# A change to a kernel

A Trainium2 kernel in raw Bass. Each change is traced through the code before it is run; then its result is given, and at the end why.

## The inputs

The reference program's inputs, by name, type and shape:

~~~text
x: float32 [128, 64, 768]
adj: bool [128, 64, 64]
L0_gnn_Wq: float32 [768, 768]
L0_gnn_bq: float32 [768]
L0_gnn_Wk: float32 [768, 768]
L0_gnn_bk: float32 [768]
L0_gnn_Wv: float32 [768, 768]
L0_gnn_bv: float32 [768]
L0_gnn_Wf: float32 [768, 768]
L0_gnn_bf: float32 [768]
L1_gnn_W: float32 [12, 768, 64]
L1_gnn_b: float32 [64]
L1_gnn_w_src: float32 [12, 64, 1]
L1_gnn_w_dst: float32 [12, 64, 1]
L1_gnn_H_w: float32 [768, 768]
L1_gnn_H_b: float32 [768]
~~~

## The kernel

This version passes the check below. Parts that the changes do not touch are left out, as marked.

~~~python
from contextlib import ExitStack
import concourse.bass as bass
import numpy as np
from concourse import mybir
F32 = mybir.dt.float32
F16 = mybir.dt.float16
BF16 = mybir.dt.bfloat16
U32 = mybir.dt.uint32
U8 = mybir.dt.uint8
ALU = mybir.AluOpType
ACT = mybir.ActivationFunctionType
AX_X = mybir.AxisListType.X
AX_XY = mybir.AxisListType.XY
MAX_OVER_PARTITIONS = bass.bass_isa.ReduceOp.max
P = 128
# ... lines 16 to 20 left out
DMA = 16
# ... lines 22 to 29 left out
WQ, WK, WV, WF, WL, WG = range(6)
BY_LARGEST = (WL,)
# ... lines 32 to 46 left out
def build_two_layer_gnn(nc, x, adj, wq, bq, wk, bk, wv, bv, wf, bf, wl, b1, w_src, w_dst, wg, bg, out):
    G, N, C = x.shape
    KT = C // P
# ... lines 50 to 54 left out
    assert 2 * N == P and KT == H0 and E1 == N
# ... lines 56 to 58 left out
    with ExitStack() as ctx:
        def sb(name, shape, dt=F32):
            return ctx.enter_context(nc.sbuf_tensor(name, shape, dt))
        def sem(name):
            return ctx.enter_context(nc.semaphore(name))
        pair_att = [ctx.enter_context(nc.psum_tensor(f"pair_att{t}", [P, 1024], F32)) for t in range(2)]
        pair_prj = [ctx.enter_context(nc.psum_tensor(f"pair_prj{t}", [P, 1024], F32)) for t in range(2)]
        w_hi = sb("w_hi", [P, 6, KT, C], F16)
        w_lo = sb("w_lo", [P, 6, KT, C], F16)
        bf_row = sb("bf_row", [P, C])
        h_hi = sb("h_hi", [P, T, C], F16)
        bv_col = sb("bv_col", [P, KT])
# ... lines 71 to 74 left out
        bq_col = sb("bq_col", [P, KT])
        bk_col = sb("bk_col", [P, KT])
# ... lines 77 to 90 left out
        to_true = sb("to_true", [P, 1])
# ... lines 92 to 97 left out
        w_undo = sb("w_undo", [P, 8])
# ... lines 99 to 116 left out
        arena = sb("arena", [P, 23 * C + 2 * N])
        def units(first, n):
            return arena[:, first * C:(first + n) * C]
        def tiles(first):
            return units(first, T).rearrange("p (t c) -> p t c", t=T)
        def split(first, shape, **k):
            v = units(first, 2).bitcast(F16)
# ... lines 124 to 127 left out
        ht1_hi, ht1_lo = split(9, "p (k n) -> p k n", k=KT)
# ... lines 129 to 131 left out
        ht0_hi, ht0_lo = split(17, "p (k n) -> p k n", k=KT)
        qt = units(19, 2).rearrange("p (k n) -> p k n", k=KT)
        ct_hi, ct_lo = split(19, "p (t k n) -> p t k n", t=T, k=KT)
        past_qt = 21 * C + N
        kt = arena[:, past_qt:past_qt + 2 * C].rearrange("p (k n) -> p k n", k=KT)
        p0_place = sb("p0_place", [P, C])
        p0 = p0_place[:].rearrange("p (h n) -> p h n", h=T * H0)
        p1_place = sb("p1_place", [P, T * C])
        p1 = p1_place[:].rearrange("p (t a n) -> p t a n", t=T, a=H1)
        vals_hi, vals_lo = [p1_place[:, n * C:(n + 1) * C].bitcast(F16).rearrange("p (t c) -> p t c", t=T)
                            for n in range(2)]
        def halves(place, first, **k):
            return [place[:, first + n * C:first + (n + 1) * C].bitcast(F16).rearrange("p (a n) -> p a n", **k)
                    for n in range(2)]
        pt0 = halves(arena, past_qt, a=T * H0)
        pt1 = [halves(arena, 7 * C, a=H1), halves(p1_place, 0, a=H1)]
        GAPS = H1 + 1
        SPREAD = (GAPS + H1) * N
        def spread(first):
            return [arena[:, first + n * SPREAD // 2:first + (n + 1) * SPREAD // 2].bitcast(F16) for n in range(2)]
        e0 = spread(19 * C)
        e1 = spread(past_qt)
        def blocks(e):
            return e[:, N:].rearrange("p (a z n) -> p a z n", a=H1, z=2)[:, :, 0, :]
        def gaps_in(flat):
            return flat.rearrange("p (s u n) -> p s u n", s=2, u=GAPS + H1)[:, :, 0:GAPS + H1:2, :]
        def gaps(first):
            return gaps_in(arena[:, first:first + SPREAD].bitcast(F16))
        h_lo = rows.rearrange("p t c -> p (t c)").bitcast(F16).rearrange("p (t s c) -> p t s c", t=T, s=2)[:, :, 0, :]
        h_hi_full = h_hi[:].rearrange("p t c -> p (t c)").bitcast(F32)
# ... lines 162 to 168 stand in the diff
        end_e1 = [end_flat[:, n * SPREAD:(n + 1) * SPREAD] for n in range(2)]
        end_pt1 = halves(arena, 17 * C, a=H1)
        end_gate = spent[1][:, 3 * C:5 * C].rearrange("p (t c) -> p t c", t=T)
        end_p = [[v.rearrange("p a n -> p (a n)")[:, 0:C].rearrange("p (a n) -> p a n", a=H1) for v in pt]
                 for pt in (pt1[0], end_pt1)]
        def is_end(g):
            return isinstance(g, int) and g >= GROUPS - 2
        def end_units(n, first):
            return [spent[n][:, u * C:(u + 1) * C] for u in range(first, first + 3)]
        def scratch(t, g):
            if is_end(g):
                return end_units(0, 3 * t) if g == GROUPS - 2 else end_units(1, 6 + 3 * t)
            return s1, s2, s3
        def tanh_scratch(t, g):
            if isinstance(g, int) and g == GROUPS - 1:
                return end_units(0, 6 + 3 * t)
            return s1, s2, s3
        def held(g):
# ... lines 187 to 193 left out
        def context_of(t, g):
            return pair_att[t][:, 512 * g:512 * g + H0 * N].rearrange("p (k n) -> p k n", k=KT)
        LANDED = 2 * T * DMA
        logit_rhs = [s.bitcast(BF16)[:, 0:C] for s in (s2, s3)]
        staging = [s.rearrange("p (k n) -> p k n", k=KT)
# ... lines 199 to 201 left out
        weight_loaded = [[sem(f"weight_loaded{m}_{half}") for half in range(2)] for m in range(6)]
# ... lines 203 to 211 left out
        weight_ready = sem("weight_ready")
# ... lines 213 to 228 left out
        first_lo = sem("first_lo")
# ... lines 230 to 250 left out
        q_psum = sem("q_psum")
        q_ready = sem("q_ready")
        k_psum = sem("k_psum")
        k_ready = sem("k_ready")
# ... lines 255 to 309 left out
        max1_ready = sem("max1_ready")
        shifted1 = sem("shifted1")
        exp1_ready = sem("exp1_ready")
        sum1_ready = sem("sum1_ready")
        rinv1_ready = sem("rinv1_ready")
        rinv1_scaled = sem("rinv1_scaled")
        o_psum = sem("o_psum")
        o_norm = sem("o_norm")
        o_biased = sem("o_biased")
        o_min = sem("o_min")
        h_again = sem("h_again")
        o_exp = sem("o_exp")
        elu_ready = sem("elu_ready")
        diff_ready = sem("diff_ready")
        gated = sem("gated")
        y_ready = sem("y_ready")
        block = ctx.enter_context(nc.Block())
        def columns(half):
# ... lines 328 to 334 stand in the diff
        def made_ready(m, half):
            return LOW_ORDER.index((m, half)) + 1
        def chunk(c):
            return slice(c * P, (c + 1) * P)
        def steps(eng, one):
            def flags(i):
                return [0 <= g < GROUPS for g in (i, i - 1, i - 2, i + 1)]
            for i in (0, 1):
                one(i, *flags(i))
            with eng.Fori(2, GROUPS - 1) as i:
                one(i, True, True, True, True)
            for i in range(GROUPS - 1, GROUPS + 2):
                one(i, *flags(i))
        @block.sync
        def _(sp):
            weights = [wq, wk, wv, wf, wl, wg]
            def load_weight(m):
                w = weights[m].rearrange("(k p) n -> p k n", p=P)
                for half in range(2):
                    sp.dma_start(staging[m][:, :, columns(half)], w[:, :, columns(half)])\
                        .then_inc(weight_loaded[m][half], DMA)
            sp.dma_start(rows[:, 0, :], x_g[0, :, 0, :]).then_inc(rows_early, DMA)
            sp.dma_start(rows[:, 1, :], x_g[0, :, 1, :]).then_inc(rows_loaded, DMA)
            load_weight(WQ)
            sp.dma_start(bv_row, bv.partition_broadcast(P)).then_inc(bv_loaded, DMA)
            for dst, src in ((bq_col, bq), (bk_col, bk)):
                sp.dma_start(dst[:], src).then_inc(columns_loaded, DMA)
            with nc.allow_non_contiguous_dma(reason="one column of 768 values"):
                sp.dma_start(bv_col[:], bv.rearrange("(k p) -> p k", p=P)).then_inc(bv_loaded, DMA)
            load_weight(WK)
            load_weight(WV)
            sp.dma_start(adj_u8[:], adj_g[0]).then_inc(adj_loaded, DMA)
            load_weight(WF)
            sp.dma_start(bf_row[:], bf.partition_broadcast(P)).then_inc(bf_loaded, DMA)
            sp.wait_ge(t_first, 2)
            sp.dma_start(rows, x_g[1]).then_inc(rows_loaded, DMA)
            sp.dma_start(x1, x_g[0]).then_inc(x1_loaded, DMA)
            sp.wait_ge(weight_ready, made_ready(WK, 1))
            load_weight(WG)
            for dst, src in ((bg_row[:], bg), (b1_row[:], b1)):
                sp.dma_start(dst, src.partition_broadcast(P)).then_inc(const_loaded, DMA)
            for dst, src in ((src_row, w_src), (dst_row, w_dst)):
                sp.dma_start(dst[:], src.rearrange("a e o -> (a e o)").partition_broadcast(P)).then_inc(const_loaded, DMA)
            sp.wait_ge(weight_ready, made_ready(WQ, 1))
            load_weight(WL)
            def transpose_rows(n, part, ht, g):
                after_held(sp, transposes_held, (hi_made, lo_made)[part][n], 2 * g + 2 if n else 2 * g)
                for t in range(T):
                    sp.dma_start_transpose(ht[:, :, t * P:(t + 1) * P], (h_hi, h_lo)[part][:, t, :])\
                        .then_inc(ht_landed[n], DMA)
            def transpose_blocks(pt, e, landed):
                for g in range(2):
                    r = slice(N * g, N * g + N)
                    sp.dma_start_transpose(pt[:, :, r], e[r, (1 - g) * N:(1 - g) * N + 2 * C]).then_inc(landed, DMA)
            def one(i, now, mid, last, nxt):
                j, p = i - 1, i - 2
                first = isinstance(i, int) and i == 0
                tail, final = mid and not now, last and not mid
                def first_probabilities(g, zeroed):
# ... lines 394 to 403 left out
                def store(g, t):
                    after_alone(sp, eye_made, y_ready, 2 * g + t + 1)
                    sp.dma_start(out_g[g, :, t, :], held(g)[:, t, :]).then_inc(out_stored, DMA)
# ... lines 407 to 416 left out
                def load_adjacency():
                    after_alone(sp, eye_made, not_adj_made, i)
                    sp.dma_start(adj_u8[:], adj_g[i]).then_inc(adj_loaded, DMA)
# ... lines 420 to 425 left out
                if mid:
                    if isinstance(j, int) and j == 0:
                        sp.wait_ge(weight_ready, made_ready(WG, 1))
# ... lines 429 to 437 left out
                if now and not first and not second:
                    load_adjacency()
                if nxt and not first:
                    after_alone(sp, eye_made, ht_landed[1], LANDED * (j + 1))
                    sp.dma_start(rows, x_g[i + 1]).then_inc(rows_loaded, DMA)
# ... lines 443 to 445 left out
                if now and mid:
                    after_alone(sp, eye_made, full_made[1], 2 * j + 2)
                    after_alone(sp, eye_made, kept, j + 1)
                    sp.dma_start(x1, x_g[i]).then_inc(x1_loaded, DMA)
                if now and not first:
# ... lines 451 to 456 left out
                    after_held(sp, transposes_held, v_psum, 2 * i + 2)
                    transpose_rows(0, 0, ht0_hi, i + 1)
                    transpose_rows(0, 1, ht0_lo, i + 1)
                if mid:
                    first_probabilities(j, j + 1)
            steps(sp, one)
            sp.wait_ge(out_stored, 2 * DMA * GROUPS)
        @block.tensor
        def _(pe):
            def weight(m, k, part):
                return (w_hi, w_lo)[part][:, m, k, :]
            WIDE_FIRST, NARROW_FIRST = ((0, 512), (512, C)), ((512, C), (0, 512))
            def project_rows(m, lhs, t, pair, done, between=None, pieces=WIDE_FIRST):
                for lo, hi in pieces:
                    for k in range(KT):
                        for n, (a, b) in enumerate(((0, 0), (0, 1), (1, 0))):
                            mm = nc.tensor.matmul(pair[:, lo:hi], lhs(a, k), weight(m, k, b)[:, lo:hi],
                                                  start=(k == 0 and n == 0), stop=(k == KT - 1 and n == 2))
# ... lines 475 to 486 stand in the diff
                for c in range(3):
                    o = (3 * half + c) * P
                    for k in range(KT):
                        for n, (a, b) in enumerate(((0, 0), (0, 1), (1, 0))):
                            mm = nc.tensor.matmul(pair[:, c * 256:(c + 1) * 256], weight(m, k, a)[:, o:o + P],
                                                  (ht0_hi, ht0_lo)[b][:, k, :],
                                                  start=(k == 0 and n == 0), stop=(k == KT - 1 and n == 2))
                mm.then_inc(done, 1)
            def transpose_rows(t, done):
                for k in range(KT):
                    mm = nc.tensor.transpose(pair_prj[t][:, k * P:(k + 1) * P], rows[:, t, k * P:(k + 1) * P], ident[:])
                mm.then_inc(done, 1)
            def attend1(t, g):
                for a in range(H1):
                    c = slice(a * E1, (a + 1) * E1)
                    pt1_hi, pt1_lo = pt1_of(t, g)
                    parts = ((pt1_hi, h1v_hi), (pt1_hi, h1v_lo), (pt1_lo, h1v_hi))
                    for n, (pt, hv) in enumerate(parts):
                        mm = nc.tensor.matmul(pair_att[t][:, c], pt[:, a, :], hv[:, t, c], start=(n == 0), stop=(n == 2))
                mm.then_inc(o_psum, 1)
            def bias_of_values():
                pe.wait_ge(bv_split, 2)
                pe.wait_ge(v_ready, 2)
                pe.wait_ge(weight_ready, made_ready(WF, 1))
                for lo, hi in ((0, 512), (512, C)):
                    for k in range(KT):
                        for n, (a, b) in enumerate(((0, 0), (0, 1), (1, 0))):
                            mm = nc.tensor.matmul(pair_prj[1][:, lo:hi], (bv_hi, bv_lo)[a][:, k, :],
                                                  weight(WF, k, b)[:, lo:hi],
                                                  start=(k == 0 and n == 0), stop=(k == KT - 1 and n == 2))
                mm.then_inc(bv_psum, 1)
# ... lines 518 to 521 left out
            def one(i, now, mid, last, nxt):
                j, p = i - 1, i - 2
                first = isinstance(i, int) and i == 0
                first_mid = isinstance(i, int) and i == 1
                tail, final = mid and not now, last and not mid
                def end_transpose(t):
                    pe.wait_ge(end_full, t + 1)
                    for k in range(KT):
                        mm = nc.tensor.transpose(pair_prj[t][:, k * P:(k + 1) * P], rows[:, t, k * P:(k + 1) * P],
                                                 ident[:])
                    mm.then_inc(end_turned, 1)
                def project_h(t, between=None):
                    if tail:
                        pe.wait_ge(end_lo, t + 1)
                    else:
                        pe.wait_ge(ht_landed[1], LANDED * (j + 1))
                    if now:
                        pe.wait_ge(v_ready, 2 * i + t + 1)
                    project_rows(WL, lambda a, k: (ht1_hi, ht1_lo)[a][:, k, t * P:(t + 1) * P], t,
                                 pair_prj[t], h_psum, between)
                def turn_probabilities():
                    pe.wait_ge(p0_ready, 1)
                    for a in range(T * H0):
                        for g in range(2):
                            r = slice(g * N, (g + 1) * N)
                            mm = nc.tensor.matmul(pair_att[0][r, a * N:(a + 1) * N], p0[r, a, :], ident[r, r], start=True,
                                                  stop=True)
# ... lines 549 to 554 stand in the diff
                                 pair_prj[t], v_psum, between, WIDE_FIRST if between is None else NARROW_FIRST)
                def attend(t):
                    if t == 0:
                        pe.wait_ge(h_ready, 2 * p + 2)
                    pe.wait_ge(pt1_hi_landed[t], GRAPHS * (p + 1))
                    pe.wait_ge(pt1_lo_landed[t], GRAPHS * (p + 1))
                    attend1(t, p)
                def scores():
                    pe.wait_ge(k_ready, 2 * i + 2)
                    for t in range(T):
                        if last:
                            pe.wait_ge(o_norm, 2 * p + t + 1)
                        else:
                            after(pe, ct_ready, 2 * i - 1 + t)
                        for h in range(H0):
                            for g in range(2):
                                nodes = slice(t * P + g * N, t * P + (g + 1) * N)
                                mm = nc.tensor.matmul(pair_att[t][g * N:(g + 1) * N, h * N:(h + 1) * N],
                                                      qt[:, h, nodes], kt[:, h, nodes], start=True, stop=True)
                        mm.then_inc(s_psum, 1)
                def context(t):
                    pe.wait_ge(v_ready, 2 * i + t + 1)
                    if first:
# ... lines 578 to 582 left out
                    for h in range(H0):
                        for n, (v, pt) in enumerate(parts0):
                            for g in range(2):
                                r = slice(g * N, (g + 1) * N)
                                mm = nc.tensor.matmul(pair_att[t][:, 512 * g + h * N:512 * g + (h + 1) * N],
                                                      v[r, t, h * P:(h + 1) * P], pt[r, t * H0 + h, r],
                                                      start=(n == 0), stop=(n == 2))
                    mm.then_inc(ct_psum, 1)
                def project_gate(t, between=None):
                    if first_mid:
                        pe.wait_ge(weight_ready, made_ready(WG, 1))
                    pe.wait_ge(h_ready, 2 * j + t + 1)
                    project_rows(WG, lambda a, k: (ht1_hi, ht1_lo)[a][:, k, t * P:(t + 1) * P], t,
                                 pair_prj[t], g_psum, between, WIDE_FIRST if between is None else NARROW_FIRST)
                def logit_operands():
# ... lines 598 to 601 left out
                    for t in range(T):
                        mm = nc.tensor.matmul(pair_prj[0][:, 512 + t * N:512 + (t + 1) * N],
                                              dst_terms[:, t, :], node_eye[:], start=True, stop=True)
                    mm.then_inc(rhs_psum, 1)
                    for t in range(T):
                        mm = nc.tensor.matmul(pair_prj[0][:, t * P:(t + 1) * P],
                                              parts_place[:, t * 2 * PARTS1:t * 2 * PARTS1 + P], ident_bf[:],
                                              start=True, stop=True)
                    mm.then_inc(lhs_psum, 1)
                def logits():
                    for t in range(T):
                        pe.wait_ge(logit_lhs_ready, j + 1)
                        pe.wait_ge(logit_rhs_ready, 2 * j + t + 1)
                        if now:
# ... lines 616 to 618 left out
                        for lo, hi in ((0, 512), (512, C)):
                            mm = nc.tensor.matmul(pair_att[t][:, lo:hi], logit_lhs[:, t, :],
                                                  logit_rhs[t][:, lo:hi], start=True, stop=True)
                        mm.then_inc(z_psum, 1)
# ... lines 623 to 629 left out
                def end_logits(t):
                    pe.wait_ge(logit_lhs_ready, j + t + 1)
                    pe.wait_ge(logit_rhs_ready, 2 * j + t + 1)
                    for lo, hi in ((0, 512), (512, C)):
                        mm = nc.tensor.matmul(pair_att[t][:, lo:hi], logit_lhs[:, t, :], logit_rhs[t][:, lo:hi],
                                              start=True, stop=True)
                    mm.then_inc(z_psum, 1)
                def end_turn(t):
                    pe.wait_ge(exp1_ready, 2 * j + t + 1)
                    for a in range(H1):
                        for g in range(2):
                            r = slice(g * N, (g + 1) * N)
                            mm = nc.tensor.matmul(pair_att[t][r, a * N:(a + 1) * N], p1[r, t, a, :], ident[r, r],
                                                  start=True, stop=True)
                    mm.then_inc(end_turned, 1)
                def end_attend(t):
# ... lines 646 to 648 left out
                    for a in range(H1):
                        c = slice(a * E1, (a + 1) * E1)
                        for n, (pt, hv) in enumerate(((hi, h1v_hi), (hi, h1v_lo), (lo, h1v_hi))):
                            for g in range(2):
                                r = slice(g * N, (g + 1) * N)
                                mm = nc.tensor.matmul(pair_att[t][r, c], pt[r, a, :], hv[r, t, c], start=(n == 0),
                                                      stop=(n == 2))
                    mm.then_inc(o_psum, 1)
                def project_output(t):
                    pe.wait_ge(ct_ready, 2 * i + t + 1)
                    if first and t == 1:
# ... lines 660 to 663 left out
                    elif mid:
# ... lines 665 to 667 left out
                    project_rows(WF, lambda a, k: (ct_hi, ct_lo)[a][:, t, k, :], t, pair_prj[t], f_psum)
                if tail:
                    end_transpose(0)
                    attend(0)
                    project_h(0, between=lambda: end_transpose(1))
                    attend(1)
                    project_h(1)
                    end_operands(0)
                    project_gate(0, between=lambda: end_logits(0))
                    end_operands(1)
                    project_gate(1, between=lambda: end_logits(1))
                    end_turn(0)
                    end_turn(1)
                    return
                if final:
                    end_attend(0)
                    end_attend(1)
                    return
# ... lines 686 to 693 stand in the diff
                        pe.wait_ge(ht_landed[0], LANDED * i)
                        after(pe, x1_ready, 2 * i - 1)
                        project_columns(WQ, 0, pair_prj[0], q_psum)
                        after(pe, x1_ready, 2 * i)
# ... lines 698 to 714 stand in the diff
                    scores()
                    project_v(0)
                    project_v(1, between=turn_probabilities)
                elif now:
                    project_v(0)
                    scores()
                    project_v(1)
                if mid:
                    if first_mid:
                        pe.wait_ge(weight_ready, made_ready(WL, 1))
                    project_h(0)
                    project_h(1)
                    project_gate(0)
                if now:
                    context(0)
                    context(1)
                if first:
                    bias_of_values()
# ... lines 733 to 735 left out
                if now:
# ... lines 737 to 740 left out
        def _(dve):
# ... lines 742 to 746 left out
            def col(tensor, n):
                return tensor[:, n:n + 1]
# ... lines 749 to 751 left out
            def largest(m, half):
                dve.wait_ge(weight_loaded[m][half], DMA)
                nc.vector.tensor_reduce(w_top[:, m, half:half + 1], staging[m][:, :, columns(half)], AX_XY, ALU.max,
                                        apply_absolute_value=True).then_inc(weight_top[m], 1)
            def scale_weight(m):
                dve.wait_ge(weight_all, m + 1)
                scale(nc.vector.tensor_tensor(col(w_pow, m), w_all[:, m, 0:1], w_all[:, m, 1:2],
                                              ALU.max if m in BY_LARGEST else ALU.add))
                power_of_two(col(w_pow, m), col(w_pow, m))
                scale(nc.vector.reciprocal(col(w_rec, m), col(w_pow, m)))
                nc.vector.tensor_scalar(col(w_scale, m), col(w_rec, m), W_TOP, None, ALU.mult).then_inc(weight_scaled, 1)
                undo = 1.0 / W_TOP if m == WF else 1.0 / (W_TOP * HN)
                scale(nc.vector.tensor_scalar(col(w_undo, m), col(w_pow, m), undo, None, ALU.mult))
                if m == WL:
                    scale(nc.vector.tensor_scalar(col(w_undo, 7), col(w_undo, WL), 1.0 / (HV * P_TOP), None, ALU.mult))
            def split_bias_of_values():
                dve.wait_ge(bv_loaded, 2 * DMA)
                scale(nc.vector.tensor_reduce(col(w_pow, 6), bv_row, AX_X, ALU.max, apply_absolute_value=True))
                power_of_two(col(w_pow, 6), col(w_pow, 6))
                scale(nc.vector.reciprocal(col(w_rec, 6), col(w_pow, 6)))
                scale(nc.vector.tensor_scalar(col(bv_scale, 0), col(w_rec, 6), B_TOP, None, ALU.mult))
                scale(nc.vector.tensor_scalar(col(bv_scale, 1), col(w_pow, 6), 1.0 / B_TOP, None, ALU.mult))
                across = bv_col[:].unsqueeze(2).broadcast_to([P, KT, P])
                nc.vector.tensor_scalar(bv_hi, across, col(bv_scale, 0), None, ALU.mult).then_inc(bv_split, 1)
                dve.wait_ge(bv_split, 1)
                nc.vector.scalar_tensor_tensor(bv_lo, across, col(bv_scale, 0), bv_hi, ALU.mult,
                                               ALU.subtract).then_inc(bv_split, 1)
            def undo_with_values():
                scale(nc.vector.tensor_tensor(col(w_undo, 6), col(w_undo, WF), col(bv_scale, 1), ALU.mult))
                scale(nc.vector.tensor_scalar(col(w_pow, 7), col(w_pow, WV), 1.0 / (VS * W_TOP * HN), None, ALU.mult))
                scale(nc.vector.tensor_tensor(col(w_undo, WF), col(w_undo, WF), col(w_pow, 7), ALU.mult))
            def low_weight(m, half):
                dve.wait_ge(weight_hi, made_high(m, half))
                nc.vector.scalar_tensor_tensor(w_lo[:, m, :, columns(half)], staging[m][:, :, columns(half)],
                                               col(w_scale, m), w_hi[:, m, :, columns(half)],
                                               ALU.mult, ALU.subtract).then_inc(weight_ready, 1)
# ... lines 788 to 824 left out
            def biased_columns(half, pair, dst, bias, undo, ready):
                nc.vector.scalar_tensor_tensor(
                    dst[:, 3 * half:3 * half + 3, :], pair[:, 0:C].rearrange("p (c n) -> p c n", c=3), undo,
                    bias[:, 3 * half:3 * half + 3].unsqueeze(2).broadcast_to([P, 3, 2 * P]),
                    ALU.mult, ALU.add).then_inc(ready, 1)
            def p1_low(t, g):
# ... lines 831 to 833 left out
                elif not is_end(g):
                    dve.wait_ge(pt1_lo_landed[0], GRAPHS * (g + 1))
                elif g == GROUPS - 1:
# ... lines 837 to 840 left out
            def sum_and_invert(t, g):
# ... lines 842 to 847 left out
                nc.vector.tensor_scalar(rinv1[:, t, :], rinv1[:, t, :], col(w_undo, 7), None, ALU.mult)\
# ... lines 849 to 902 left out
            dve.wait_ge(rows_early, DMA)
            first_variance(0)
            dve.wait_ge(rows_loaded, DMA)
# ... lines 906 to 908 left out
            largest(WQ, 1)
            split_bias_of_values()
            scale_weight(WQ)
            dve.wait_ge(first_hi, 1)
            nc.vector.tensor_tensor(ht0_lo, ht_first, ht0_hi, ALU.subtract).then_inc(first_lo, 1)
            largest(WK, 1)
            dve.wait_ge(columns_loaded, 2 * DMA)
            def one(i, now, mid, last, nxt):
                j, p = i - 1, i - 2
                first = isinstance(i, int) and i == 0
                tail, final = mid and not now, last and not mid
                def h_low(t):
                    dve.wait_ge(th_ready, 2 * j + t + 1)
                    nc.vector.scalar_tensor_tensor(h1v_lo[:, t, :], pair_prj[t][:, 0:C], HV, h1v_hi[:, t, :],
# ... lines 923 to 928 left out
                def low_values(t):
                    dve.wait_ge(v_hi_ready, 2 * i + t + 1)
                    nc.vector.scalar_tensor_tensor(vals_lo[:, t, :], pair_prj[t][:, 0:C], VS, vals_hi[:, t, :],
                                                   ALU.mult, ALU.subtract).then_inc(v_ready, 1)
                def scaled_scores():
                    dve.wait_ge(adj_loaded, DMA * (i + 1))
# ... lines 935 to 978 left out
                def h_low(t):
                    dve.wait_ge(h_hi_ready, 2 * j + t + 1)
                    nc.vector.scalar_tensor_tensor(h1v_lo[:, t, :], pair_prj[t][:, 0:C], HV, h1v_hi[:, t, :],
                                                   ALU.mult, ALU.subtract).then_inc(h_ready, 1)
                def context_low(t):
                    dve.wait_ge(ct_hi_ready, 2 * i + t + 1)
                    for g in range(2):
                        lo = nc.vector.scalar_tensor_tensor(ct_lo[:, t, :, g * N:(g + 1) * N], context_of(t, g), 1.0 / P_TOP,
                                                            ct_hi[:, t, :, g * N:(g + 1) * N], ALU.mult, ALU.subtract)
                    lo.then_inc(ct_ready, 1)
                def keep_x1(t):
                    dve.wait_ge(bf_added, 2 * i + t + 1)
                    dve.wait_ge(f_psum, 2 * i + t + 1)
                    nc.vector.scalar_tensor_tensor(x1[:, t, :], pair_prj[t][:, 0:C], col(w_undo, WF), x1[:, t, :],
                                                   ALU.mult, ALU.add).then_inc(x1_ready, 1)
                def gate_argument(t):
                    dve.wait_ge(g_psum, 2 * j + t + 1)
                    nc.vector.scalar_tensor_tensor(gate_of(j)[:, t, :], pair_prj[t][:, 0:C], col(w_undo, WG),
# ... lines 997 to 1011 left out
                def spread_over_heads(t):
                    dve.wait_ge(rhs_psum, j + 1)
                    nc.vector.tensor_tensor(
                        logit_rhs[t].rearrange("p (a n) -> p a n", a=H1),
                        pair_prj[0][:, 512 + t * N:512 + (t + 1) * N].unsqueeze(1).broadcast_to([P, H1, N]),
# ... lines 1017 to 1054 left out
                                              neg_l1[:].unsqueeze(2).broadcast_to([P, H1, N])).then_inc(masked1, 1)
                def end_probabilities_low(t):
                    dve.wait_ge(end_hi, T + t + 1)
                    hi, lo = end_p[t]
                    nc.vector.scalar_tensor_tensor(lo, heads1(pair_att[t][:, 0:C]), P_TOP, hi, ALU.mult, ALU.subtract)\
                        .then_inc(end_lo, 1)
                def shift1(t):
                    n = 2 * j + t + 1
                    dve.wait_ge(masked1, n)
                    nc.vector.tensor_reduce(max1[:, t, :], p1[:, t], AX_X, ALU.max).then_inc(max1_ready, 1)
                    dve.wait_ge(max1_ready, n)
                    nc.vector.tensor_tensor(p1[:, t], p1[:, t], max1[:, t, :].unsqueeze(2).broadcast_to([P, H1, N]),
                                            ALU.subtract).then_inc(shifted1, 1)
                def fold_bias():
                    dve.wait_ge(bf_loaded, DMA)
                    dve.wait_ge(bv_psum, 1)
                    nc.vector.scalar_tensor_tensor(bf_row[:], pair_prj[1][:, 0:C], col(w_undo, 6), bf_row[:],
                                                   ALU.mult, ALU.add).then_inc(bf_folded, 1)
                if first:
# ... lines 1074 to 1100 stand in the diff
                    dve.wait_ge(rows_loaded, 2 * DMA)
                    variance(0, rows, 1)
                    context_low(0)
                    context_low(1)
                    offset(0, 1)
                    fold_bias()
                    low_part(0, 0, 1)
                    low_part(0, 1, 2)
                    keep_x1(0)
                    largest(WL, 0)
                    largest(WL, 1)
                    keep_x1(1)
                    scale_weight(WL)
                    nc.vector.tensor_scalar(not_adj[:], adj_u8[:], -1.0, 1.0, ALU.mult, ALU.add)\
                        .then_inc(not_adj_made, 1)
                    scale_weight(WG)
                    return
                def end_variance(t):
# ... lines 1119 to 1132 left out
                def end_low(t):
                    dve.wait_ge(end_hi, t + 1)
                    nc.vector.tensor_tensor(ht1_lo[:, :, t * P:(t + 1) * P],
                                            pair_prj[t][:, 0:C].rearrange("p (k n) -> p k n", k=KT),
# ... lines 1137 to 1190 left out
                if now:
                    dve.wait_ge(q_psum, 2 * i + 1)
                    biased_columns(0, pair_prj[0], qt, bq_col, col(w_undo, WQ), q_ready)
                if isinstance(i, int) and i == 1:
                    low_weight(WL, 0)
# ... lines 1196 to 1200 left out
                if now:
                    dve.wait_ge(q_psum, 2 * i + 2)
                    biased_columns(1, pair_prj[1], qt, bq_col, col(w_undo, WQ), q_ready)
                if isinstance(i, int) and i == 1:
                    low_weight(WL, 1)
# ... lines 1206 to 1208 left out
                if now:
                    dve.wait_ge(k_psum, 2 * i + 1)
# ... lines 1211 to 1213 left out
                    biased_columns(0, pair_prj[0], kt, bk_col, col(w_undo, WK), k_ready)
                if isinstance(i, int) and i == 1:
                    low_weight(WG, 0)
# ... lines 1217 to 1219 left out
                if now:
                    dve.wait_ge(k_psum, 2 * i + 2)
                    biased_columns(1, pair_prj[1], kt, bk_col, col(w_undo, WK), k_ready)
                if isinstance(i, int) and i == 1:
                    low_weight(WG, 1)
# ... lines 1225 to 1227 left out
                if nxt and not second:
                    dve.wait_ge(rows_loaded, DMA * (i + 2))
# ... lines 1230 to 1234 left out
                if now:
# ... lines 1236 to 1241 left out
                if second:
                    dve.wait_ge(rows_loaded, DMA * (i + 2))
# ... lines 1244 to 1259 left out
                if now:
# ... lines 1261 to 1263 left out
                if now:
# ... lines 1265 to 1281 left out
                elif now:
# ... lines 1283 to 1289 left out
                if now:
# ... lines 1291 to 1295 left out
        def _(act):
            def magnitudes(m, half):
                act.wait_ge(weight_loaded[m][half], DMA)
                nc.scalar.activation(w_hi[:, m, :, columns(half)], staging[m][:, :, columns(half)], ACT.Abs,
                                     accum_out=w_top[:, m, half:half + 1]).then_inc(weight_top[m], 1)
            def high_weight(m, half):
                act.wait_ge(weight_scaled, m + 1)
                nc.scalar.activation(w_hi[:, m, :, columns(half)], staging[m][:, :, columns(half)], ACT.Copy,
                                     scale=w_scale[:, m:m + 1]).then_inc(weight_hi, 1)
# ... lines 1305 to 1312 left out
            def p1_high(t, g):
# ... lines 1314 to 1317 left out
                elif t == 1:
# ... lines 1319 to 1343 left out
            for t in range(T):
                act.wait_ge(t_first, t + 1)
                nc.scalar.activation(ht_first[:, :, t * P:(t + 1) * P],
                                     pair_prj[t][:, 0:C].rearrange("p (k n) -> p k n", k=KT), ACT.Copy)\
                    .then_inc(first_whole, 1)
            magnitudes(WQ, 0)
            act.wait_ge(first_whole, 2)
            nc.scalar.activation(ht0_hi, ht_first, ACT.Copy).then_inc(first_hi, 1)
            magnitudes(WK, 0)
            high_weight(WQ, 0)
            high_weight(WQ, 1)
            high_weight(WK, 0)
            magnitudes(WV, 0)
            high_weight(WK, 1)
            for half in range(2):
                magnitudes(WF, half)
            for half in range(2):
                high_weight(WV, half)
            def one(i, now, mid, last, nxt):
                j, p = i - 1, i - 2
                first = isinstance(i, int) and i == 0
                tail, final = mid and not now, last and not mid
                def high_values(t):
                    act.wait_ge(v_psum, 2 * i + t + 1)
                    nc.scalar.activation(vals_hi[:, t, :], pair_prj[t][:, 0:C], ACT.Copy, scale=VS)\
                        .then_inc(v_hi_ready, 1)
                def h_tanh(t):
# ... lines 1371 to 1373 left out
                    elif t == 0:
# ... lines 1375 to 1377 left out
                    nc.scalar.activation(tanh_scratch(t, j)[0], pair_prj[t][:, 0:C], ACT.Tanh, scale=w_undo[:, WL:WL + 1])\
                        .then_inc(th_ready, 1)
                def h_high(t):
                    if tail:
                        act.wait_ge(o_psum, 2 * p + t + 1)
                    nc.scalar.activation(h1v_hi[:, t, :], pair_prj[t][:, 0:C], ACT.Copy, scale=HV)\
# ... lines 1384 to 1397 left out
                def logit_left():
                    act.wait_ge(lhs_psum, j + 1)
                    nc.scalar.activation(logit_lhs[0:PARTS1].rearrange("p t n -> p (t n)"),
                                         pair_prj[0][0:PARTS1, 0:T * P], ACT.Copy).then_inc(logit_lhs_ready, 1)
# ... lines 1402 to 1413 left out
                def end_high(t):
                    act.wait_ge(end_turned, t + 1)
                    nc.scalar.activation(ht1_hi[:, :, t * P:(t + 1) * P],
                                         pair_prj[t][:, 0:C].rearrange("p (k n) -> p k n", k=KT), ACT.Copy)\
# ... lines 1418 to 1449 left out
                    output_exp(1, p)
                    return
                if last:
                    p1_high(1, p)
                if mid:
                    act.wait_ge(shift_ready[1], j + 1)
                    act.wait_ge(ht_landed[0], LANDED * i)
                    normalise(1, x1)
                if last:
                    output_parts(0, p)
                    output_parts(1, p)
                if now and not first:
                    high_values(0)
                second = isinstance(i, int) and i == 1
                def normalise_next():
                    act.wait_ge(shift_ready[0], i + 2)
                    act.wait_ge(ht_landed[1], LANDED * (j + 1))
                    normalise(0, rows)
# ... lines 1468 to 1477 stand in the diff
                        r = slice(g * N, (g + 1) * N)
                        nc.scalar.activation(pt0[0][r, :, r],
                                             pair_att[0][r, 0:C].rearrange("p (a n) -> p a n", n=N), ACT.Copy, scale=P_TOP)\
                            .then_inc(pt0_hi_made, 1)
                    high_values(1)
                elif now:
                    act.wait_ge(s_psum, 2 * i + 2)
                    nc.scalar.activation(gaps(19 * C), zero[:].unsqueeze(2).unsqueeze(3).broadcast_to([P, 2, GAPS, N]),
                                         ACT.Copy).then_inc(p0_gaps, 1)
                    act.wait_ge(shifted0, i + 1)
                    nc.scalar.activation(p0, p0, ACT.Exp).then_inc(exp0_ready, 1)
                    high_values(1)
                    act.wait_ge(p0_ready, i + 1)
                    nc.scalar.activation(blocks(e0[0]), p0, ACT.Copy, scale=P_TOP).then_inc(p0_hi_made, 1)
                if second:
                    act.wait_ge(weight_ready, made_ready(WG, 1))
                if mid:
                    h_parts(0)
# ... lines 1496 to 1499 left out
                if now:
                    context_high(0)
                    context_high(1)
                if first:
                    act.wait_ge(shift_ready[0], 2)
                    normalise(0, rows)
                    act.wait_ge(weight_ready, made_ready(WF, 1))
                    for half in range(2):
                        magnitudes(WG, half)
                if mid:
# ... lines 1510 to 1516 left out
                    if now and not nxt:
# ... lines 1518 to 1520 left out
                if first:
                    for m in (WL, WG):
                        for half in range(2):
                            high_weight(m, half)
            steps(act, one)
        @block.gpsimd
        def _(pool):
# ... lines 1528 to 1535 left out
            nc.gpsimd.memset(to_true[:], 1.0 / HN).then_inc(const_made, 1)
# ... lines 1537 to 1555 left out
            for m in (WQ, WK, WV, WF):
# ... lines 1557 to 1559 left out
            pool.wait_ge(const_loaded, 4 * DMA)
            def one(i, now, mid, last, nxt):
                j, p = i - 1, i - 2
                first = isinstance(i, int) and i == 0
                tail, final = mid and not now, last and not mid
# ... lines 1565 to 1577 left out
                def keep_scales():
                    pool.wait_ge(h_again, 2 * p + 2)
                    pool.wait_ge(tile_shift, T + 1)
                    both = to_true[:].broadcast_to([P, T])
                    nc.gpsimd.tensor_tensor(keep_rstd[:], rstd[1][:], both, ALU.mult)
                    nc.gpsimd.tensor_tensor(keep_shift[:], shift[1][:], both, ALU.mult).then_inc(kept, 1)
                def keep_copy():
                    after(pool, out_stored, 2 * DMA * j)
                    after(pool, full_made[1], 2 * j + 2)
                    both = to_true[:].broadcast_to([P, T])
# ... lines 1588 to 1590 left out
                def products(t):
# ... lines 1592 to 1595 left out
                    elif not tail:
# ... lines 1597 to 1633 left out
                if second:
                    pool.wait_ge(weight_ready, made_ready(WG, 1))
# ... lines 1636 to 1640 left out
                if nxt and not first:
# ... lines 1642 to 1654 left out
                if now:
                    pool.wait_ge(x1_loaded, DMA * (i + 1))
                    if first:
# ... lines 1658 to 1660 left out
                if now and not nxt:
                    end_power(0)
                if first:
                    top_weight(WL)
                    top_weight(WG)
# ... lines 1666 to 1684 left out
~~~

## The check

Each version is built for the chip and then run in the instruction-level simulator with its race detector on. The run must end, and the outputs must be finite and agree with the reference within bounds. A version can fail by a data race, a semaphore race, a deadlock, NaN or inf, wrong values, a read of memory that it has not written, or a refusal by the build. The simulator fills memory that was never written with NaN and refuses most reads of bytes that still belong to an earlier tile.

## Change 1, to the kernel above

~~~diff
--- before.py
+++ after.py
@@ -162,7 +162,7 @@
         bv_row = h_hi_full
         bv_hi, bv_lo = [units(12, 1).bitcast(F16)[:, n * C:(n + 1) * C].rearrange("p (k n) -> p k n", k=KT)
                         for n in range(2)]
-        ht_first = kt
+        ht_first = p1_place[:].rearrange("p (k n) -> p k n", k=KT)
         late_hi, late_lo = [w[:, WL:WG + 1].rearrange("p m k n -> p (m k n)").bitcast(F32) for w in (w_hi, w_lo)]
         spent = [w[:, WQ:WF + 1].rearrange("p m k n -> p (m k n)").bitcast(F32) for w in (w_hi, w_lo)]
         end_flat = w_lo[:, WQ].rearrange("p k n -> p (k n)")[:, 0:2 * SPREAD]
@@ -328,7 +328,7 @@
             return slice(half * (C // 2), (half + 1) * (C // 2))
         GRAPHS = 2 * DMA
         HIGH_ORDER = [(m, half) for m in (WQ, WK, WV, WF, WL, WG) for half in range(2)]
-        LOW_ORDER = [(WK, 0), (WK, 1), (WQ, 0), (WV, 0), (WV, 1), (WF, 0), (WF, 1), (WQ, 1), (WL, 0), (WL, 1), (WG, 0),
+        LOW_ORDER = [(WK, 0), (WK, 1), (WV, 0), (WV, 1), (WQ, 0), (WF, 0), (WF, 1), (WQ, 1), (WL, 0), (WL, 1), (WG, 0),
                      (WG, 1)]
         def made_high(m, half):
             return HIGH_ORDER.index((m, half)) + 1
@@ -475,12 +475,12 @@
                     if between is not None and (lo, hi) == pieces[0]:
                         between()
                 mm.then_inc(done, 1)
-            def first_columns(half, pair, done):
-                pe.wait_ge(weight_loaded[WQ][half], DMA)
+            def first_columns(m, half, pair, done):
+                pe.wait_ge(weight_loaded[m][half], DMA)
                 for c in range(3):
                     o = (3 * half + c) * P
                     for k in range(KT):
-                        mm = nc.tensor.matmul(pair[:, c * 256:(c + 1) * 256], staging[WQ][:, k, o:o + P],
+                        mm = nc.tensor.matmul(pair[:, c * 256:(c + 1) * 256], staging[m][:, k, o:o + P],
                                               ht_first[:, k, :], start=(k == 0), stop=(k == KT - 1))
                 mm.then_inc(done, 1)
             def project_columns(m, half, pair, done):
@@ -549,6 +549,7 @@
                     mm.then_inc(p0_turned, 1)
                 def project_v(t, between=None):
                     if first:
+                        pe.wait_ge(first_lo, 1)
                         pe.wait_ge(weight_ready, made_ready(WV, 1))
                     pe.wait_ge(k_ready, 2 * i + t + 1)
                     project_rows(WV, lambda a, k: (ht0_hi, ht0_lo)[a][:, k, t * P:(t + 1) * P], t,
@@ -686,8 +687,8 @@
                 if now:
                     if first:
                         pe.wait_ge(first_whole, 2)
-                        first_columns(0, pair_prj[0], q_psum)
-                        first_columns(1, pair_prj[1], q_psum)
+                        first_columns(WQ, 0, pair_prj[0], q_psum)
+                        first_columns(WQ, 1, pair_prj[1], q_psum)
                     else:
                         if first_mid:
                             pe.wait_ge(weight_ready, made_ready(WQ, 1))
@@ -698,17 +699,18 @@
                         project_columns(WQ, 1, pair_prj[1], q_psum)
                 if last:
                     attend(0)
-                if now:
-                    if first:
-                        pe.wait_ge(first_lo, 1)
-                        pe.wait_ge(weight_ready, made_ready(WK, 0))
+                if first:
+                    pe.wait_ge(q_ready, 1)
+                    first_columns(WK, 0, pair_prj[0], k_psum)
+                elif now:
                     pe.wait_ge(q_ready, 2 * i + 1)
                     project_columns(WK, 0, pair_prj[0], k_psum)
                 if last:
                     attend(1)
-                if now:
-                    if first:
-                        pe.wait_ge(weight_ready, made_ready(WK, 1))
+                if first:
+                    pe.wait_ge(q_ready, 2)
+                    first_columns(WK, 1, pair_prj[1], k_psum)
+                elif now:
                     pe.wait_ge(q_ready, 2 * i + 2)
                     project_columns(WK, 1, pair_prj[1], k_psum)
                 if first:
@@ -1074,27 +1076,27 @@
                     dve.wait_ge(q_psum, 1)
                     biased_columns(0, pair_prj[0], qt, bq_col, col(to_true, 0), q_ready)
                     scale_weight(WK)
-                    low_weight(WK, 0)
                     largest(WV, 1)
-                    low_weight(WK, 1)
                     dve.wait_ge(q_psum, 2)
                     biased_columns(1, pair_prj[1], qt, bq_col, col(to_true, 0), q_ready)
+                    low_weight(WK, 0)
+                    scale_weight(WV)
+                    low_weight(WK, 1)
                     dve.wait_ge(k_psum, 1)
-                    biased_columns(0, pair_prj[0], kt, bk_col, col(w_undo, WK), k_ready)
-                    scale_weight(WV)
+                    biased_columns(0, pair_prj[0], kt, bk_col, col(to_true, 0), k_ready)
+                    low_weight(WV, 0)
+                    low_weight(WV, 1)
+                    scale_weight(WF)
                     low_weight(WQ, 0)
-                    low_weight(WV, 0)
                     dve.wait_ge(k_psum, 2)
-                    biased_columns(1, pair_prj[1], kt, bk_col, col(w_undo, WK), k_ready)
-                    low_weight(WV, 1)
+                    biased_columns(1, pair_prj[1], kt, bk_col, col(to_true, 0), k_ready)
                     scaled_scores()
                     shift0()
-                    scale_weight(WF)
+                    low_weight(WF, 0)
                     normal0()
-                    low_weight(WF, 0)
+                    low_weight(WF, 1)
                     low_values(0)
                     turned_low()
-                    low_weight(WF, 1)
                     low_values(1)
                     undo_with_values()
                     low_weight(WQ, 1)
@@ -1468,10 +1470,10 @@
                 if nxt and not first and not second:
                     normalise_next()
                 if first:
+                    high_weight(WF, 0)
+                    high_weight(WF, 1)
                     act.wait_ge(shifted0, 1)
                     nc.scalar.activation(p0, p0, ACT.Exp).then_inc(exp0_ready, 1)
-                    high_weight(WF, 0)
-                    high_weight(WF, 1)
                     high_values(0)
                     act.wait_ge(p0_turned, 1)
                     for g in range(2):
~~~

### Trace

1. The diff in order.
- `ht_first` moves from `kt` (arena, 2C fp32) to `p1_place` (T*C = 2C fp32).
- `LOW_ORDER` puts WV before (WQ, 0).
- `first_columns` gains `m` and reads `staging[m]`.
- `project_v` gains a wait for `first_lo`.
- The WQ calls pass `WQ`.
- PE computes K with `first_columns(WK, ...)` from `staging[WK]` and `ht_first` into `pair_prj[0]` and `pair_prj[1]`. The waits on `first_lo` and `weight_ready` for WK go.
- DVE's first trip is reordered, and K's undo becomes `to_true`.
- ACT's `high_weight(WF, ...)` moves before the wait on `shifted0`.

2. `ht_first` in `p1_place`. Shape: KT=6 times 256 is 1536 = 2C, which fits. Writer: ACT fills columns for t=0 and t=1 from `pair_prj[t]`, each with `then_inc(first_whole, 1)`. PE waits `first_whole` 2, and so does ACT before `first_hi`. DVE reads it after `first_hi`. Every printed reader has its writer.

3. Does a later write to `p1_place` hit a reader of `ht_first`? `vals_hi` and `vals_lo` fill its two halves. `high_values(0)` waits `v_psum` 1, posted by `project_v(0)`. PE issues that after `first_columns(WK, 1)`, and the Trainium skill's TensorE page says matmuls start and complete in program order, so the K reads are over. DVE's read in `first_lo` is covered by the new `pe.wait_ge(first_lo, 1)` in `project_v`, which precedes `v_psum`. `low_values` follows `v_hi_ready`. Closed.

4. `LOW_ORDER` against DVE's issue: WK0, WK1, WV0, WV1, WQ0, then WF0, WF1, WQ1. That matches the new list: made_ready is 2 for (WK,1), 4 for (WV,1), 7 for (WF,1) and 8 for (WQ,1). `scale_weight` still runs WQ, WK, WV, WF, so the `weight_scaled` counts 1 to 4 match `m + 1`.

5. Can the moved ACT and DVE work deadlock? `high_weight(WF, 0)` waits `weight_scaled` 4. DVE posts it in `scale_weight(WF)`, before `scaled_scores`. That needs `weight_all` 4, fed by the WF magnitudes that ACT issues before `one`. `low_weight(WV, 0)` and `low_weight(WV, 1)` need `weight_hi` 5 and 6, also issued before `one`. `low_weight(WF, 0)` needs 7, and ACT posts it without waiting for `shifted0`. PE's K halves wait `q_ready` 1 and 2, both posted by DVE before it waits `k_psum` 1. `project_v(0)` waits `weight_ready` 4, posted before `k_psum` 2 is awaited. No cycle.

6. Values of K. `ht_first` holds the normalised rows times HN in fp32 and `staging[WK]` holds the raw weight, so the product needs 1/HN. `to_true` is memset to `1.0 / HN`, and the Q path on this trip uses the same column. DVE used it for Q already, so its first reader has not moved earlier. The K scale is right.

7. PSUM reuse. `first_columns(WK, 0)` overwrites `pair_prj[0]` after `q_ready` 1, which DVE posts on reading Q half 0; half 1 waits `q_ready` 2. Each c covers 256 fp32, so no matmul crosses a 512-column bank. Two groups in one bank run one after another on disjoint columns. Closed.

8. `staging[WK]` has a new reader. Who writes that memory next? SP runs `sp.wait_ge(weight_ready, made_ready(WK, 1))` and then `load_weight(WG)`, which writes `staging[WG]`. Later it waits `made_ready(WQ, 1)` and runs `load_weight(WL)`. The right-hand list of `staging` is left out. The printed lines narrow it down: each area takes 6C fp32 and the arena has 23C + 2N, so six separate areas (36C) do not fit there. `late_hi` and `late_lo` give two more areas, of 6C each, in the WL and WG parts of `w_hi` and `w_lo`. They do not suit WL and WG themselves, whose halves are written there while `staging` is still read. A load of WG that waits exactly for the last low part of WK marks reuse of WK's area, as WL's wait marks reuse of WQ's.

9. Is SP's wait enough for the new reader? Before, the last readers of `staging[WK]` were ACT and DVE; `low_weight(WK, 1)` waits `weight_hi` for (WK,1) and posts `weight_ready` 2. PE read only `w_hi`, `w_lo` and `ht0`, so 2 released the area. Now the DVE sequence is:
- Q half 1, posting `q_ready` 2;
- `low_weight(WK, 0)`, making `weight_ready` 1;
- `scale_weight(WV)`;
- `low_weight(WK, 1)`, making `weight_ready` 2;
- only then `dve.wait_ge(k_psum, 1)`.

Nothing on the way to 2 waits for `k_psum`. `weight_hi` comes from ACT and `weight_all` carries weight maxima; neither follows PE's K products.

10. PE side by hand. After `q_ready` 1, PE runs 18 fp32 matmuls over `staging[WK]` columns 0 to 383, then posts `k_psum` 1. After `q_ready` 2 it runs 18 more over columns 384 to 767 and posts `k_psum` 2. PE may start the second half no earlier than `q_ready` 2, and SP may start WG's DMA after two more DVE low parts. Both hang from `q_ready` 2, with no edge between them.

11. Could another SP wait order it? Before this one SP has only `t_first` 2, posted by the transposes before any projection. Neither `k_psum` nor `k_ready` is awaited before `load_weight(WG)`. The WG DMA can therefore write bytes that PE still reads. WQ's area does not share this: WL waits for 8, and DVE has by then waited `q_psum` 2.

12. Weighing. Scales, counts, PSUM and `p1_place` close. The unordered pair is PE's reads of `staging[WK]` in `first_columns(WK, ...)` against SP's load of WG. The missing edge is there on every schedule, so the race detector should meet it before any value is compared. The one reservation is the unprinted list of staging areas, though the waits point to the alias. The forecast is a data race.

Verdict before the run: it fails with a data race (chance of passing: 10 in 100).

### Result

The version failed with a data race.

~~~text
RaceCondition: Single-core race (core 0)
WRITE(arena) without proper synchronization with prior op READ(arena) which is PE instruction #49, but this WRITE is only synchronized with PE instructions through #48. The current op is SDMA packets on HWDGE queue of SP (qSPDynamicHW) engines 0,1,2,3,4,5,6,7,8,9,10,11,12,13,14,15 (#18 on engine 0).
Prior Instruction I-354 :  PE Matmult wait:S[weight_loaded1_0]>=16 out=[dt.float32@pair_prj0_set:[[1024, 128], [1, 256]]] in=[dt.float32@p1_place_set:[[1536, 128], [1, 256]], dt.float32@arena_set+4608:[[17792, 128], [1, 128]]] start_tensor_calc=True stop_tensor_calc=False tile_size=(128, 128) tile_position=(0, 0) 
Current Instruction I-72 :  SP DMACopy wait:S[weight_ready]>=2 out=[dt.float32@arena_set+4608:[[17792, 128], [768, 6], [1, 384]]] in=[dt.float32@in_L1_gnn_H_w_set:[[768, 128], [98304, 6], [1, 384]]] queue=qSPDynamicHW mode=Copy oob_is_err=True cce_op=AluOpType.bypass single_packet=False ant_dge_precooked=True  update:S[weight_loaded5_0]+=16
~~~

## Trying a fix

Steps 8 to 11 found it: prior I-354 is PE's matmul #49 on `weight_loaded1_0`, reading `arena_set+4608`; current I-72 is SP's WG write there, waiting only for `weight_ready` 2. SP needs PE's completion too, so `k_psum` 2 belongs beside that wait; both halves are then released.

~~~diff
--- before.py
+++ after.py
@@ -371,4 +371,5 @@
             sp.dma_start(x1, x_g[0]).then_inc(x1_loaded, DMA)
             sp.wait_ge(weight_ready, made_ready(WK, 1))
+            sp.wait_ge(k_psum, 2)
             load_weight(WG)
             for dst, src in ((bg_row[:], bg), (b1_row[:], b1)):
~~~

`k_psum` 2 comes with PE's last read of `staging[WK]`, so both WG loads follow both K halves; `weight_ready` 2 still covers DVE and ACT. PE needs only inputs that SP issued earlier and `q_ready` 2, so no deadlock appears. Later `k_psum` increments follow the counted ones on PE. WL's reuse of WQ stays ordered through DVE's `q_psum` waits. A hidden race in left-out lines is the remaining risk. Chance of passing: 88 in 100.

The patched version passed the check.

The run confirms that SP's wait for `k_psum` 2 closes the reported race; the patched version was not run on a chip. It cures the fault. It gives up the overlap of WG's first-half load, and of the constant loads behind it, with PE's second K half. "PE needs only inputs that SP issued earlier and `q_ready` 2" is too narrow: PE also waits `first_whole` 2, which ACT posts. No other printed place needs mending.

## Why change 1 failed

A write that reuses memory must be ordered after every prior reader; the rule comes from the message and the code. In the passing kernel PE read `w_hi`, `w_lo` and `ht0` for K, so `weight_ready` 2 covered every printed reader of the area. A chip could be harmed too: the Trainium skill's overview calls unsynced concurrent access to one memory a real hazard, and WG's values could enter K.

The trace in hindsight. Steps 8, 9 and 11 decided it and hold.

Step 10 holds as well: 18 matmuls a half, 3 times 6, is the right count, and "Both hang from `q_ready` 2" speaks of PE's second half and SP's DMA. PE's first half waits for `q_ready` 1 and for its own weight load, and is just as unordered against the WG load; it is the half that the message names.

Step 8 inferred the alias from waits, since the `staging` list was left out; the message settles it.

To carry over. When an engine is switched to read a staging buffer directly, check that the wait which releases the buffer for its next load also follows that engine's reads, not only the earlier readers'.
